# A change to a kernel

A Trainium2 kernel in raw Bass. Each change is traced through the code before it is run; then its result is given, and at the end why.

## The inputs

From the reference program:

~~~python
kernel_name = 'mk_xattn_ffn_d4_seqx_r8_f1ecb8'
~~~

The reference program's inputs, by name, type and shape:

~~~text
x: float32 [16, 64, 512]
ctx_4096: float32 [16, 64, 512]
L0_xattn_Wq: float32 [64, 64]
L0_xattn_bq: float32 [64]
L0_xattn_Wk: float32 [64, 64]
L0_xattn_bk: float32 [64]
L0_xattn_Wv: float32 [64, 64]
L0_xattn_bv: float32 [64]
L0_xattn_Wo: float32 [64, 64]
L0_xattn_bo: float32 [64]
L0_ffn_w_gate: float32 [256, 512]
L0_ffn_s_wgate: float32 [256]
L0_ffn_w_up: float32 [256, 512]
L0_ffn_s_wup: float32 [256]
L0_ffn_w_down: float32 [512, 256]
L0_ffn_s_wdown: float32 [512]
L0_ffn_inv_gate: float32 [512]
L0_ffn_inv_up: float32 [512]
L0_ffn_inv_inter: float32 [256]
L1_xattn_Wq: float32 [512, 4096]
L1_xattn_Wk: float32 [512, 1024]
L1_xattn_Wv: float32 [512, 1024]
L1_xattn_Wo: float32 [4096, 512]
L1_xattn_q_norm_w: float32 [128]
L1_xattn_k_norm_w: float32 [128]
L1_ffn_weight: float32 [512, 512]
L1_ffn_bias: float32 [512]
L2_xattn_Wq: float32 [512, 512]
L2_xattn_Wk: float32 [512, 128]
L2_xattn_Wv: float32 [512, 128]
L2_xattn_Wo: float32 [512, 512]
L2_ffn_A: float32 [64, 16, 512]
L2_ffn_B: float32 [64, 512, 16]
L2_ffn_Wr: float32 [64, 512]
L3_xattn_Wq: float32 [1536, 512]
L3_xattn_Wk: float32 [384, 512]
L3_xattn_Wv: float32 [384, 512]
L3_xattn_Wo: float32 [512, 1536]
L3_ffn_weight_q3: int32 [8192, 32]
L3_ffn_weight_ranges: float16 [8192, 2]
L3_ffn_bias: float16 [512]
~~~

## The kernel

This version passes the check below. Parts that the changes do not touch are left out, as marked.

~~~python
from contextlib import ExitStack
import numpy as np
import concourse.bass as bass
from concourse import mybir
F32 = mybir.dt.float32
F32R = mybir.dt.float32r
BF16 = mybir.dt.bfloat16
F16 = mybir.dt.float16
I32 = mybir.dt.int32
ALU = mybir.AluOpType
ACT = mybir.ActivationFunctionType
AX = mybir.AxisListType.X
ADD, SUB, MUL, MAX, MIN = ALU.add, ALU.subtract, ALU.mult, ALU.max, ALU.min
NT = 8
# ... lines 15 to 18 left out
BIG = 31448
def view(ap, offset, dims):
    return bass.AP(tensor=ap.tensor, offset=ap.offset + offset, ap=[list(ap.ap[0])] + [list(d) for d in dims])
# ... lines 22 to 25 left out
def pipeline(starts, stages, first=()):
    at = {s: i for i, s in enumerate(starts)}
    ks = sorted(reversed(range(len(stages))), key=lambda k: stages[k][0] not in first)
    for step in range(starts[-1] + len(stages)):
        out = []
        for k in ks:
            name, on = stages[k]
            u = at.get(step - k)
            if u is not None:
                i = on(u)
                if i is not None:
                    out.append((name, i))
        yield out
def every(u):
    return u
def stage_order():
    order = []
    def run(steps, *pipes):
        n = 0
        while steps is None or n < steps:
            for k, p in enumerate(pipes):
                got = next(p, None)
                if got is None:
                    if k == 0 and steps is None:
                        return
                else:
                    order.extend(got)
            n += 1
    def together(stages, *sides):
        for k in range(len(stages) + 1):
            for side, at in sides:
                if at == k:
                    run(1, side)
            if k < len(stages) and stages[k] is not None:
                order.append(stages[k])
    def unit_steps(n, stages):
        for step in range(n + max(late for _, late in stages)):
            yield [(name, step - late) if 0 <= step - late < n else None for name, late in stages]
# ... lines 64 to 76 left out
    l2_kv = pipeline(range(4), [("l2_kv", every)])
    l2 = ["l2_q", "l2_a", "l2_s", "l2_z", "l2_t", "l2_v", "l2_c"]
# ... lines 79 to 88 stand in the diff
    for step in range(4 * NT + 4):
        if step == 4 * NT + 3:
            order.append(("l1_begin", 0))
        together(next(att0), (ffn0, 4), (ffn0, 7))
    for _ in range(3):
# ... lines 94 to 97 left out
    for _ in range(4):
        together(next(att1), (ffn0, 3), (ffn0, 6), (ffn0, 9))
    order.append(("f1_begin", 0))
    for step, stages in enumerate(att1, 7):
# ... lines 102 to 113 left out
    for _ in range(4):
        got = next(pipe2)
        together(got, (ffn1, 0), (ffn1, min(3, len(got))))
# ... lines 117 to 129 stand in the diff
assert len(ORDER) == len(set(ORDER))
def psum_uses(stage, i):
# ... lines 132 to 147 left out
    if stage in ("f0_down", "l1_turn") and i == NT - 1:
        return [("p", (4,))]
    if stage in ("f0_gate", "f0_down") and i < NT - 1:
        return [("p", (6,))]
    if stage in ("f0_gate", "l1_turn"):
# ... lines 153 to 158 left out
        return [("q", (2,)), ("k", (3,))]
    if stage in ("l1_s", "l1_t", "l1_v"):
# ... lines 161 to 168 stand in the diff
    if stage == "l2_q":
        return [(r, sh) for r in range(4)]
    if stage in ("l2_a", "l2_v", "l2_c", "f2_turn", "f2_a", "f2_o", "l3_turn"):
# ... lines 172 to 174 left out
    if stage == "l2_t":
# ... lines 176 to 186 stand in the diff
        return [("p", (6 + i % 2,))]
# ... lines 188 to 194 left out
        self.bank, self.n = bank, n
def psum_table():
    rings, fillings, table = {}, [0] * 8, {}
    for stage, i in ORDER:
# ... lines 199 to 204 left out
PSUM = psum_table()
def layer_norms():
    stats, rows = {}, {}
    for stage, i in ORDER:
# ... lines 209 to 214 left out
        elif stage in ("f0_norm", "f1_norm") or stage.endswith("_rows") and stage != "l0_rows":
# ... lines 216 to 225 left out
    def wait_ge(self, sem, value):
        if value > self.met.get(sem.name, 0):
            self.e.wait_ge(sem, value)
            self.met[sem.name] = value
    def mark(self, ins):
        self.n += 1
        ins.then_inc(self.own, 1)
# ... lines 233 to 235 left out
        self.last, self.sent = None, {}
    def to(self, sem):
        self.sent[sem.name] = self.sent.get(sem.name, 0) + 1
        self.last = sem, self.sent[sem.name]
        return sem, 1
class Signals:
    pass
def build_program(nc, d, out):
    ctx = ExitStack()
    with ctx:
        def sb(name, shape, dt=F32):
            return ctx.enter_context(nc.sbuf_tensor(name, shape, dt))
        def sem(name):
            return ctx.enter_context(nc.semaphore(name))
        S = Signals()
        full = [sem(f"bank{b}_full") for b in range(8)]
        free = [sem(f"bank{b}_free") for b in range(8)]
        for use in PSUM.values():
            use.full, use.free = full[use.bank], free[use.bank]
        S.dve, S.act, S.pool = sem("dve_step"), sem("act_step"), sem("pool_step")
        S.mv, S.rstd, S.xn = sem("ln_stats"), sem("ln_rstd"), sem("ln_rows")
        S.zero, S.zp, S.two = sem("dve_constants"), sem("pool_constants"), sem("l0_wo_masked")
        S.cp, S.qx, S.band = sem("l0_windows"), sem("l0_q_masked"), sem("l0_band")
        S.exp0, S.rc0, S.pn0 = sem("l0_exp"), sem("l0_reciprocal"), sem("l0_probs")
        S.mg, S.qs, S.qg, S.qu = sem("f0_smoothed"), sem("f0_step"), sem("f0_q_gate"), sem("f0_q_up")
        S.sg, S.sx, S.it, S.mi, S.qi = (sem("f0_gate"), sem("f0_exp"), sem("f0_inter"), sem("f0_inter_smoothed"),
                                        sem("f0_q_inter"))
        S.x0f, S.cth, S.ctl = sem("f0_x"), sem("ctx_high"), sem("ctx_low")
# ... lines 264 to 270 stand in the diff
        S.mx4, S.xb = sem("mxfp4"), sem("x_bias")
        S.kx, S.e2, S.r2, S.p2 = sem("l2_k_masked"), sem("l2_exp"), sem("l2_reciprocal"), sem("l2_probs")
        S.nm, S.g2, S.w3f = sem("f2_max"), sem("f2_exp"), sem("f3_weight")
        D = Signals()
        D.x = [sem(f"d_row{t}") for t in range(NT)]
        D.cn = [sem(f"d_cn{k}") for k in range(2)]
        D.ident, D.nw, D.w0, D.f0, D.ct = sem("d_ident"), sem("d_nw"), sem("d_w0"), sem("d_f0"), sem("d_ct")
# ... lines 278 to 283 stand in the diff
            return banks[use.bank // 2][:, 512 * (use.bank % 2):512 * (use.bank % 2) + 512]
# ... lines 285 to 295 left out
        with ExitStack() as places:
            CXh, CXl = [places.enter_context(nc.sbuf_tensor(n, [128, 8192], F32R))[:, :] for n in ("CXh", "CXl")]
        CXf = [sb(n, [128, 8192])[:, :] for n in ("CXhf", "CXlf")]
        cT, LT = CXf[1], CXf[0]
        R0 = 0
        R1, RF, RW = R0 + 7224, R0 + 19512, R0 + 28376
        with ExitStack() as places:
            here = [0]
            def at(name, lo, n, dt=F32R):
                if lo > here[0]:
                    places.enter_context(nc.sbuf_tensor(f"before_{name}", [128, lo - here[0]], F32))
                here[0] = lo + n
                return places.enter_context(nc.sbuf_tensor(name, [128, n], dt))[:, :]
            woh, wol = at("woh", R1, 2048), at("wol", R1 + 2048, 2048)
            oh, ol = at("oh", R1 + 4096, 1024), at("ol", R1 + 5120, 1024)
            wqh, wql = at("wqh", R1 + 6144, 2048), at("wql", R1 + 8192, 2048)
            wkh, wkl = at("wkh", R1 + 10240, 1024), at("wkl", R1 + 11264, 1024)
            w2h, w2l = at("w2h", R0 + 27288, 1024), at("w2l", RW + 2048, 1024)
        with ExitStack() as places:
# ... lines 315 to 323 stand in the diff
            w3fh, w3fl = at("w3fh", R0 + 12384, 2048), at("w3fl", R0 + 14432, 2048)
        big = sb("big", [128, BIG])
        def carve(lo, hi):
            pos = [lo]
            def al(n, dt=F32):
                k = n if dt in (F32, I32) else (n + 1) // 2
                a = big[:, pos[0]:pos[0] + k]
                pos[0] += k
                assert pos[0] <= hi <= BIG, (pos[0], hi)
                return a if dt == F32 else a.bitcast(dt)
            return al
        def slots(al, n, size, dt=F32):
            return [al(size, dt) for _ in range(n)]
# ... lines 337 to 340 left out
        def x_tiles(part, c, t, n):
            return view(part, c * 2048 + t * 256 + 64, [[256, n], [1, 128]])
        def x_tile(part, t):
            return view(part, t * 256 + 64, [[2048, 4], [1, 128]])
        def kv_rows(part, c, b, n=1):
            return part[:, c * 2048 + b * 128:c * 2048 + b * 128 + 128 * n]
        def ctx_rows(part, c, half):
            return view(part, c * 2048 + half * 1024, [[256, 4], [192, 2], [1, 64]])
        def three(xh, xl, yh, yl):
            return (xh, yh), (xh, yl), (xl, yh)
# ... lines 351 to 353 left out
        al = carve(R0, R1 + 6144)
# ... lines 355 to 361 left out
        al = carve(R1 + 6144, R1 + 10240)
# ... lines 363 to 366 left out
        al = carve(RF, R0 + 22788)
# ... lines 368 to 372 left out
        al = carve(R0 + 22788, RW)
# ... lines 374 to 376 left out
        al = carve(RW, BIG)
        wq1, w1 = al(2048), al(1024)
        wo1 = [big[:, R1 + 2048:R1 + 4096]] + [big[:, RF:RF + 2048]] * 7
        al = carve(R0, R1)
# ... lines 381 to 384 left out
        al = carve(RF + 2048, R0 + 27288)
# ... lines 386 to 390 left out
        al = carve(RW, BIG)
        w2q, w2kv = al(2048).rearrange("p (c r n) -> p c r n", c=4, r=4), al(1024)
        al = carve(RF, RF + 520)
        M2, km = al(128), al(4)
        al = carve(R0, R0 + 9784)
# ... lines 396 to 398 left out
        al = carve(R0 + 12384, R0 + 17504)
        w2o = al(2048).rearrange("p (r n) -> p r n", r=4)
        K2, V2 = al(1024), al(2048)
        al = carve(R0 + 9784, R0 + 12384)
# ... lines 403 to 406 left out
        al = carve(RF + 520, RW)
        wa = quarters(al(4096))
# ... lines 409 to 432 stand in the diff
            return view(CXf[k // 2][r], h * 2048 + (2 * g - 2 + k % 2) * 256,
                        ([[256, n]] if n > 1 else []) + [[192, 2], [1, 64]])
        l0_done = PSUM["l0_out", 4 * NT - 1, "o"]
# ... lines 436 to 444 stand in the diff
            if kind == "l0":
                return PSUM["l0_project", 4 * t, "q"]
# ... lines 447 to 453 stand in the diff
                p = PSUM[kind + "_turn", t, "p"]
                xb = xn[:, XN[kind, t] % 2, :]
                on.wait_ge(S.xn, ROWS[kind, t] + 1)
# ... lines 457 to 461 left out
            def lt_ready(kind, t):
                u = PSUM[kind + "_turn", t, "p"]
                on.wait_ge(u.free, u.n + 1)
# ... lines 465 to 632 left out
            def weigh(p, turned, hd, v_of, pt):
                on.wait_ge(turned.free, turned.n + 1)
                on.wait_ge(p.free, p.n)
                for s in range(2):
# ... lines 637 to 650 stand in the diff
            def l1_t(i):
                turn_probs(PSUM["l1_t", i, "p"], i, E1[i % 2])
            def l1_v(i):
# ... lines 654 to 656 left out
            def l1_d(i):
                n = weight_turn(i)
                if n is not None:
                    on.wait_ge(S.mx4, n + 1)
# ... lines 661 to 667 stand in the diff
            def f1_mm(t):
# ... lines 669 to 766 left out
            def f2_b(t):
# ... lines 768 to 777 left out
            def f2_o(t):
# ... lines 779 to 783 left out
                on.wait_ge(p.free, p.n)
# ... lines 785 to 862 stand in the diff
                on.wait_ge(S.f3l, 4)
# ... lines 864 to 871 left out
            do = dict(begin=begin, l0_project=l0_project, l0_scores=l0_scores, l0_turn=l0_turn, l0_weigh=l0_weigh,
# ... lines 873 to 879 stand in the diff
                    do[stage](i)
                elif stage in ("l1_turn", "l2_turn", "f2_turn", "l3_turn", "f3_turn"):
                    turn(stage[:2], i)
        def vector_program(v):
# ... lines 884 to 936 left out
            def low_parts(lo, hi, raw, n, high, low, s):
                for j in range(n):
                    c = slice(512 * j, 512 * j + 512)
                    on.wait_ge(high, n * s + j + 1)
                    v.tensor_tensor(lo[:, c], raw[:, c], hi[:, c].bitcast(F32), SUB).then_inc(low, 1)
# ... lines 942 to 1203 left out
            def f2_h(t):
# ... lines 1205 to 1208 left out
                for n in range(2):
                    p = PSUM["f2_h", t, n]
                    on.wait_ge(p.full, p.n + 1)
                    v.tensor_tensor(hg[:, n * 512:n * 512 + 512].rearrange("p (g k) -> p g k", g=32),
                                    bank(p).rearrange("p (g k) -> p g k", g=32),
                                    bc(g5[t % 2][:, 32 * n:32 * n + 32], 16), MUL).then_inc(p.free, 1)
            def f2_o(t):
# ... lines 1216 to 1290 stand in the diff
            def f3_mm(t):
# ... lines 1292 to 1295 left out
            do = dict(begin=begin, l0_norm=l0_norm, l0_rows=l0_rows, l0_scores=l0_scores, l0_sum=l0_sum,
                      l0_out=l0_out, f0_quant=f0_quant, f0_quant_u=f0_quant_u, f0_gate=f0_gate,
# ... lines 1298 to 1304 stand in the diff
                elif (stage[:2], i) in SPLIT and stage.endswith("_turn"):
# ... lines 1306 to 1312 left out
        def scalar_program(a):
# ... lines 1314 to 1323 left out
            def high_parts(hi, raw, n, loaded, n_loaded, high):
                on.wait_ge(loaded, n_loaded)
                for j in range(n):
                    c = slice(512 * j, 512 * j + 512)
                    a.copy(hi[:, c], raw[:, c]).then_inc(high, 1)
# ... lines 1329 to 1546 left out
            def f2_a(t):
# ... lines 1548 to 1552 left out
            def f2_b(t):
# ... lines 1554 to 1556 left out
                for n in range(2):
                    p = PSUM["f2_b", t, n]
                    on.wait_ge(p.full, p.n + 1)
                    a.copy(hT[:, n * 512:n * 512 + 512], bank(p)).then_inc(p.free, 1)
# ... lines 1561 to 1633 stand in the diff
                elif stage in ("l1_turn", "l2_turn", "f2_turn", "l3_turn", "f3_turn"):
                    turn(stage[:2], i)
        def pool_program(g):
# ... lines 1637 to 1753 left out
            def l2_z(b):
                for rp in range(2):
# ... lines 1756 to 1758 left out
                    on.wait_ge(*on.last)
                    g.tensor_tensor(s3, s3, bc(r2[n % 2], 64), MUL).then_inc(*on.to(S.p2))
# ... lines 1761 to 1783 stand in the diff
                turned, x = PSUM["f3_turn", t, "p"], PSUM["l3_c", 24 + t, "p"]
                on.wait_ge(x.free, x.n + 1)
                on.wait_ge(S.w3f, 5)
# ... lines 1787 to 1789 left out
            do = dict(begin=begin, l0_norm=l0_norm, l0_project=l0_project, l0_sum=l0_sum, l0_out=l0_out, f0_norm=f0_norm,
                      f0_silu=f0_silu, f0_down=f0_down, l1_k=l1_k, l1_z=l1_z, f1_quant=f1_quant, l2_a=l2_a, l2_z=l2_z,
                      l3_z=l3_z, l3_c=l3_c, f3_mm=f3_mm)
# ... lines 1793 to 1797 left out
        def sync_program(s):
            on = Gate(s, None)
            def load(dst, src, landed):
                s.dma_start(dst, src).then_inc(landed, 16)
            def load_cn(t):
                cn, d_cn, _ = cn_place(t)
# ... lines 1804 to 1867 left out
            def l2_begin(_):
                on.wait_ge(l1_done.full, l1_done.n + 1)
                load(w2o, d["w2o"], D.w2o)
            def f2_begin(_):
# ... lines 1872 to 1878 left out
                load(w3kv, d["w3kv"], D.x3)
# ... lines 1880 to 1906 stand in the diff
            def end(_):
# ... lines 1908 to 1910 left out
                    s.dma_start(out[t], X[:, t, :]).then_inc(D.out, 16)
# ... lines 1912 to 1919 stand in the diff
        with nc.Block() as block:
# ... lines 1921 to 1941 left out
    order = np.arange(128).reshape(2, 2, 32).transpose(1, 0, 2).reshape(128)
# ... lines 1943 to 1989 left out
    w3 = np.zeros((4, 128, 3072), np.float32)
# ... lines 1991 to 1995 left out
    rg = i["L3_ffn_weight_ranges"].reshape(512, 16, 2)
# ... lines 1997 to 2014 left out
~~~

## The check

Each version is built for the chip and then run in the instruction-level simulator with its race detector on. The run must end, and the outputs must be finite and agree with the reference within bounds. A version can fail by a data race, a semaphore race, a deadlock, NaN or inf, wrong values, a read of memory that it has not written, or a refusal by the build. The simulator fills memory that was never written with NaN and refuses most reads of bytes that still belong to an earlier tile. The race detector takes semaphore waits and drains, with what follows from them, as order. Queue order serves between TensorE's matmuls and transposes, except in the row-tile case below; on another engine it does not order a compute instruction's write after an earlier compute instruction's read, whatever the distance. It also counts as data races, when nothing orders them, two engines on one PSUM bank and 32-partition quadrant, reads included; two matmuls from different row tiles of one tiling mode into one bank and quadrant; and two Pool instructions in which different Q7 cores both read or both write the same 16 partitions, the cores being counted from each operand's start partition. A wait on an engine's compute instruction covers its earlier compute instructions. Most reads of SBUF or PSUM bytes last written under another tensor's name are refused, padding included.

## Change 1, to the kernel above

~~~diff
--- before.py
+++ after.py
@@ -79,10 +79,11 @@
     f2 = ["f2_stats", "f2_rows", "f2_turn", "f2_a", "f2_h", "f2_b", "f2_o", "l3_stats", "l3_rows", "l3_turn"]
     pipe2 = pipeline(range(16), [("l2_q", early_odd)] + [(s, every) for s in l2[1:6]] + [("l2_c", odd)]
                      + [(s, odd) for s in f2], ("l2_z",))
-    pipe_kv = pipeline([0, 2, 4, 6, 7, 8, 9, 10], [("l3_kv", every)])
-    l3 = ["l3_q", "l3_a", "l3_z", "l3_t", "l3_v", "l3_c"]
+    kv = {0: [("l3_keys", 0)], 2: [("l3_values", b) for b in range(4)], 4: [("l3_keys", 1)],
+          6: [("l3_values", b) for b in range(4, 8)], 7: [("l3_keys", 2)], 8: [("l3_values", b) for b in range(8, 12)]}
+    l3 = [("l3_v", 2), ("l3_a", 0), ("l3_t", 1), ("l3_e", 0), ("l3_c", 3)]
+    att3 = unit_steps(4 * NT, l3)
     f3 = ["f3_stats", "f3_rows", "f3_turn", "f3_mm"]
-    att3 = pipeline(range(4 * NT), [(s, every) for s in l3], ("l3_z",))
     ffn3 = pipeline([2 * t + 1 for t in range(NT)], [(s, every) for s in f3])
     order.append(("begin", 0))
     att0, att1 = unit_steps(4 * NT, l0), unit_steps(8 * NT, l1)
@@ -117,13 +118,23 @@
     order.append(("f2_begin", 0))
     run(16 + 6 - 5, pipe2)
     order.append(("l3_begin", 0))
-    run(None, pipe2, pipe_kv)
-    run(None, pipe_kv)
+    for step, stages in enumerate(pipe2):
+        order.extend(stages + kv.get(step, []))
+    order.extend(("l3_q", j) for j in range(4))
     order.append(("l3_main", 0))
-    run(3 * NT + 5, att3)
-    for _ in range(10):
-        got = next(att3, [])
-        together(got, (ffn3, 0), (ffn3, min(3, len(got))))
+    order.extend([("l3_q", 4), ("l3_keys", 3)])
+    for step, stages in enumerate(att3):
+        if step < 4:
+            stages.insert(2, ("l3_values", 12 + step))
+        if step + 5 < 4 * NT:
+            stages.append(("l3_q", step + 5))
+        if step < 4 * NT:
+            stages.append(("l3_z", step))
+        if step < 27:
+            together(stages)
+        else:
+            together(stages, (ffn3, 0), (ffn3, len(stages)))
+    run(None, ffn3)
     order.append(("end", 0))
     return order
 ORDER = stage_order()
@@ -161,8 +172,12 @@
         return [("p", ({"l1_s": 4, "l1_t": 5, "l1_v": 6}[stage],))]
     if stage == "l1_d":
         return ([("w4", (3,))] if weight_turn(i) is not None else []) + [("p", (7,))]
-    if stage in ("f1_turn", "f1_mm", "l2_turn", "f3_turn", "f3_mm"):
+    if stage in ("f1_turn", "f1_mm", "l2_turn"):
         return [("p", (3,))]
+    if stage == "f3_turn":
+        return [("p", (0,))]
+    if stage == "f3_mm":
+        return [("p", (1, 3))]
     if stage == "l2_kv":
         return [("p", (0, 1))]
     sh = (0, 5, 6, 7)
@@ -176,11 +191,12 @@
         return [(0, (3,)), (1, (4,))]
     if stage in ("f2_h", "f2_b"):
         return [(0, sh), (1, sh)]
-    if stage == "l3_kv":
-        return ([(f"k{c}", (1, 2)) for c in range(3)] if i % 2 == 0
-                else [(f"v{b}", (3 + b % 2,)) for b in range(2 * i - 2, 2 * i + 2)])
+    if stage == "l3_keys":
+        return [(f"k{c}", (1, 2) if i < 3 else (2, 4)) for c in range(3)]
+    if stage == "l3_values":
+        return [("p", (3, 4) if i < 12 else (3,))]
     if stage == "l3_q":
-        return [(c, (0, 1)) for c in range(3)] if i % 4 == 0 else []
+        return [("p", (0, 1))] if i % 4 < 3 else []
     if stage in ("l3_a", "l3_t", "l3_v"):
         return [("p", ({"l3_a": 2, "l3_t": 4, "l3_v": 5}[stage],))]
     if stage == "l3_c":
@@ -264,7 +280,7 @@
         S.xh, S.ss, S.v, S.rr = sem("x_high"), sem("l1_squares"), sem("l1_v"), sem("l1_rms")
         S.wkh, S.wkl, S.w2h, S.w2l = sem("w1_high"), sem("w1_low"), sem("w2kv_high"), sem("w2kv_low")
         S.w3h, S.w3l, S.w3kh, S.w3kl = sem("w3_high"), sem("w3_low"), sem("w3kv_high"), sem("w3kv_low")
-        S.f3h, S.f3l, S.k3, S.q3 = sem("f3_high"), sem("f3_low"), sem("l3_k_heads"), sem("l3_q_heads")
+        S.f3h, S.f3l = sem("f3_high"), sem("f3_low")
         S.wo3h, S.wo3l, S.oh3 = sem("wo3_high"), sem("wo3_low"), sem("l3_out_high")
         S.wqh, S.wql, S.woh, S.wol = sem("wq_high"), sem("wq_low"), sem("wo_high"), sem("wo_low")
         S.m, S.r, S.pn, S.oh = sem("att_max"), sem("att_reciprocal"), sem("att_probs"), sem("att_out_high")
@@ -278,6 +294,8 @@
         D.wq1, D.wo1, D.kv1, D.w2q, D.mk = sem("d_wq1"), sem("d_wo1"), sem("d_kv1"), sem("d_w2q"), sem("d_masks")
         D.f1, D.x2, D.wb, D.w2o, D.f2, D.x3 = (sem("d_f1"), sem("d_x2"), sem("d_wb"), sem("d_w2o"), sem("d_f2"),
                                                sem("d_x3"))
+        D.k3 = sem("d_k3")
+        D.q3, D.o3 = [[sem(f"d_{n}3_{k}") for k in range(2)] for n in "qo"]
         D.wo3, D.w3, D.f3, D.out = sem("d_wo3"), sem("d_w3"), sem("d_f3"), sem("d_out")
         banks = [ctx.enter_context(nc.psum_tensor(f"pb{i}", [128, 1024], F32)) for i in range(4)]
         def bank(use):
@@ -315,9 +333,10 @@
             here = [0]
             w3h = at("w3h", R0 + 8192, 1536)
             w3kh = at("w3kh", R0 + 12384, 3072)
-            w3l = at("w3l", R0 + 16992, 1536)
-            woh3, wol3 = at("woh3", R0 + 20064, 1536), at("wol3", R0 + 22112, 1536)
-            oh3, ol3 = at("oh3", R0 + 24160, 768), at("ol3", R0 + 25184, 768)
+            w3l = at("w3l", R0 + 16480, 1536)
+            woh3, wol3 = at("woh3", R0 + 19552, 1536), at("wol3", R0 + 21088, 1536)
+            o3 = [at(f"o3_{k}", R0 + 24672 + 1024 * k, 1024) for k in range(2)]
+            oh3, ol3 = [[x[:, k:k + 512] for x in o3] for k in (0, 512)]
             w3kl = at("w3kl", RW, 3072)
         with ExitStack() as places:
             here = [0]
@@ -409,24 +428,24 @@
         wb = al(4096).rearrange("p (j n) -> p j n", j=8)
         al = carve(R0, R0 + 8192)
         K3a, V3 = al(2048), al(6144).rearrange("p (b n) -> p b n", b=16)
-        Q3 = carve(R0 + 9784, R0 + 11832)(2048)
-        rg = carve(R0 + 11832, R0 + 12384)(512)
+        Q3 = [big[:, R0 + 9784:R0 + 11832], big[:, R0 + 22624:R0 + 24672]]
         w3kv = big[:, RW:RW + 3072]
-        w3 = [big[:, R0 + 16992:R0 + 18528]] + [big[:, R0 + 18528:R0 + 20064]] * 3
-        wo3 = [big[:, R0 + 22112:R0 + 23648]] + [big[:, R0 + 26208:R0 + 27744]] * 3
+        w3 = [big[:, R0 + 16480:R0 + 18016]] + [big[:, R0 + 18016:R0 + 19552]] * 3
+        wo3 = [big[:, R0 + 21088:R0 + 22624]] + [big[:, R0 + 26720:R0 + 28256]] * 3
         al = carve(R0 + 28256, RW)
         m3, z3, r3 = slots(al, 2, 4), slots(al, 2, 4), slots(al, 2, 4)
         al = carve(RW, BIG)
-        E3, PT3 = slots(al, 2, 512), slots(al, 2, 512)
-        b3h, b3 = al(512, F16), al(512)
+        E3, PT3 = slots(al, 2, 512), [al(512), big[:, R0 + 11832:R0 + 12344]]
+        rg, b3h, b3 = al(512), al(512, F16), al(512)
         q3 = big[:, R0 + 14432:R0 + 16480].bitcast(I32)
         w3f = q3.bitcast(F32)
         mn, mx = [x.bitcast(F16) for x in CXf]
         def range_rows(part, c):
             return view(part, c * 4096 + 6 * 512, [[512, 2], [384, 2], [1, 128]])
+        last = slice(96, 128)
         def third(c):
             return slice(32 * c, 32 * c + 32)
-        def k3_rows(b, h, n=1, r=slice(0, 96)):
+        def k3_rows(b, h, n=1, r=slice(0, 128)):
             g, k = divmod(b, 4)
             if g == 0:
                 return K3a[r, h * 512 + k * 128:h * 512 + k * 128 + 128 * n]
@@ -436,9 +455,11 @@
         l1_done = PSUM["l1_d", 8 * NT - 1, "p"]
         l2_done = PSUM["l2_c", 7, "p"]
         f2_done = PSUM["f2_o", 7, "p"]
-        kv3_done = PSUM["l3_kv", 7, "v15"]
-        def project_use(j):
-            return PSUM["l1_d", j, "p"] if j < 64 else PSUM["l3_c", j - 64, "p"]
+        kv3_done = PSUM["l3_values", 15, "p"]
+        def q3_heads(n, r):
+            return Q3[n % 2][r].rearrange("p (b h q) -> p b h q", h=4, q=64)
+        def o3_parts(i, r, h):
+            return view(o3[i % 2][r], 128 * h, [[512, 2], [1, 128]]).bitcast(F32)
         def cn_place(t):
             return CPt[t % 2], D.cn[t % 2], 16 * (t // 2 + 1)
         def xn_user(kind, t):
@@ -447,7 +468,7 @@
             return PSUM[{"l1": "l1_turn", "l2": "l2_turn", "f2": "f2_turn", "l3": "l3_turn", "f3": "f3_turn"}[kind], t, "p"]
         def lt_user(kind, t):
             return {"l1": None, "l2": ("l1_k", 56 + t, "p"), "f2": ("l2_q", t // 2, 3), "l3": ("f2_h", t, 1),
-                    "f3": ("l3_q", 24 + t // 4 * 4, 2)}[kind]
+                    "f3": ("l3_q", 26 + t // 4 * 4, "p")}[kind]
         def tensor_program(pe):
             on = Gate(pe, None)
             def turn(kind, t):
@@ -637,14 +658,13 @@
                     a = pe.matmul(bank(p)[0:hd, s * 256:s * 256 + 256], v_of(s), pt[:, s * 256:s * 256 + 256],
                                   start=(s == 0), stop=True, skip_group_check=True)
                 a.then_inc(p.full, 1)
-            def project(p, o, size, k, parts):
+            def project(p, o, size, parts):
                 on.wait_ge(o.free, o.n + 1)
                 on.wait_ge(p.free, p.n)
                 n = 0
                 for c in range(size):
                     for x, y in three(*parts):
-                        lo = (size * k + c) * 128
-                        a = pe.matmul(bank(p), x[:, lo:lo + 128], y[:, 512 * c:512 * c + 512], start=(n == 0),
+                        a = pe.matmul(bank(p), x[:, 128 * c:128 * c + 128], y[:, 512 * c:512 * c + 512], start=(n == 0),
                                       stop=(n == 3 * size - 1))
                         n += 1
                 a.then_inc(p.full, 1)
@@ -661,7 +681,8 @@
                     on.wait_ge(S.zero, 1)
                     turn_b(PSUM["l1_d", i, "w4"], q4[n % 2])
                 on.wait_ge(S.wol, 4 * (i // NT) + 4)
-                project(PSUM["l1_d", i, "p"], PSUM["l1_v", i, "p"], 4, i % 2, (oh, ol, woh, wol))
+                k = slice(512 * (i % 2), 512 * (i % 2) + 512)
+                project(PSUM["l1_d", i, "p"], PSUM["l1_v", i, "p"], 4, (oh[:, k], ol[:, k], woh, wol))
             def f1_turn(t):
                 on.wait_ge(S.mx4, 4 + t + 1)
                 turn_b(PSUM["f1_turn", t, "p"], q4[t % 2])
@@ -785,78 +806,80 @@
                 for j in range(8):
                     a = pe.matmul(bank(p), hT[:, j * 128:j * 128 + 128], wb[:, j, :], start=(j == 0), stop=(j == 7))
                 a.then_inc(p.full, 1)
-            def l3_kv(i):
-                g = i // 2
+            def l3_keys(g):
                 lt_ready("l3", 2 * g)
                 lt_ready("l3", 2 * g + 1)
-                if i % 2 == 0:
-                    on.wait_ge(S.w3kl, 3)
-                    for k in range(3):
-                        p = PSUM["l3_kv", i, f"k{k}"]
-                        on.wait_ge(p.free, p.n)
-                        n = 0
-                        for c in range(4):
-                            for x, y in three(CXh, CXl, w3kh, w3kl):
-                                a = pe.matmul(bank(p), y[:, c * 384 + k * 128:c * 384 + k * 128 + 128],
-                                              kv_rows(x, c, 4 * g, 4), start=(n == 0), stop=(n == 11))
-                                n += 1
-                        a.then_inc(p.full, 1)
-                else:
-                    on.wait_ge(S.w3kl, 6)
-                    for b in range(4 * g, 4 * g + 4):
-                        p = PSUM["l3_kv", i, f"v{b}"]
-                        on.wait_ge(p.free, p.n)
-                        n = 0
-                        for c in range(4):
-                            for x, y in three(CXh, CXl, w3kh, w3kl):
-                                a = pe.matmul(bank(p)[:, 0:384], kv_rows(x, c, b), y[:, 1536 + c * 384:1920 + c * 384],
-                                              start=(n == 0), stop=(n == 11))
-                                n += 1
-                        a.then_inc(p.full, 1)
-            def l3_q(i):
-                h, t = divmod(i, NT)
-                if t % 4:
-                    return
+                on.wait_ge(S.w3kl, 3)
+                for k in range(3):
+                    p = PSUM["l3_keys", g, f"k{k}"]
+                    on.wait_ge(p.free, p.n)
+                    n = 0
+                    for c in range(4):
+                        for x, y in three(CXh, CXl, w3kh, w3kl):
+                            a = pe.matmul(bank(p), y[:, c * 384 + k * 128:c * 384 + k * 128 + 128],
+                                          kv_rows(x, c, 4 * g, 4), start=(n == 0), stop=(n == 11))
+                            n += 1
+                    a.then_inc(p.full, 1)
+            def l3_values(b):
+                p = PSUM["l3_values", b, "p"]
+                lt_ready("l3", b // 2)
+                on.wait_ge(S.w3kl, 6)
+                on.wait_ge(p.free, p.n)
+                n = 0
+                for c in range(4):
+                    for x, y in three(CXh, CXl, w3kh, w3kl):
+                        a = pe.matmul(bank(p)[:, 0:384], kv_rows(x, c, b), y[:, 1536 + c * 384:1920 + c * 384],
+                                      start=(n == 0), stop=(n == 11))
+                        n += 1
+                a.then_inc(p.full, 1)
+            def l3_q(j):
+                g, part = divmod(j, 4)
+                h, t = divmod(4 * g, NT)
                 on.wait_ge(S.w3l, 3 * h + 3)
                 for tt in range(t, t + 4):
                     lt_ready("l3", tt)
-                for k in range(3):
-                    p = PSUM["l3_q", i, k]
-                    on.wait_ge(p.free, p.n)
-                    n = 0
-                    for c in range(4):
-                        for x, y in three(CXh, CXl, w3h, w3l):
-                            a = pe.matmul(bank(p), y[:, c * 384 + k * 128:c * 384 + k * 128 + 128],
-                                          x_tiles(x, c, t, 4), start=(n == 0), stop=(n == 11))
-                            n += 1
-                    a.then_inc(p.full, 1)
+                for n in range(9 * part, 9 * part + 9):
+                    k, m = divmod(n, 12)
+                    c = m // 3
+                    p = PSUM["l3_q", 4 * g + k, "p"]
+                    x, y = three(CXh, CXl, w3h, w3l)[m % 3]
+                    if m == 0:
+                        on.wait_ge(p.free, p.n)
+                    a = pe.matmul(bank(p), y[:, c * 384 + k * 128:c * 384 + k * 128 + 128], x_tiles(x, c, t, 4),
+                                  start=(m == 0), stop=(m == 11))
+                    if m == 11:
+                        a.then_inc(p.full, 1)
             def l3_a(i):
                 h, t = divmod(i, NT)
-                p = PSUM["l3_a", i, "p"]
-                for c in (1, 2):
-                    q, k3 = PSUM["l3_q", i // 4 * 4, c], PSUM["l3_kv", 6, f"k{c}"]
+                p, k3 = PSUM["l3_a", i, "p"], PSUM["l3_keys", t // 2, f"k{h % 3}"]
+                for c in range(3):
+                    q = PSUM["l3_q", i // 4 * 4 + c, "p"]
                     on.wait_ge(q.free, q.n + 1)
-                    on.wait_ge(k3.free, k3.n + 1)
+                on.wait_ge(D.q3[i // 4 % 2], 48 * (i // 8 + 1))
+                on.wait_ge(k3.free, k3.n + 1)
+                if h == 3:
+                    on.wait_ge(D.k3, 16 * 39)
                 on.wait_ge(p.free, p.n)
                 for s in range(2):
                     for k in range(2):
                         c0 = (2 * (t % 4) + s) * 256 + k * 128
-                        a = pe.matmul(bank(p)[:, (2 * s + k) * 128:(2 * s + k) * 128 + 128], Q3[0:96, c0:c0 + 128],
-                                      k3_rows(2 * t + s, h), start=(s + k == 0),
-                                      stop=True, skip_group_check=True)
+                        a = pe.matmul(bank(p)[:, (2 * s + k) * 128:(2 * s + k) * 128 + 128],
+                                      Q3[i // 4 % 2][0:96, c0:c0 + 128], k3_rows(2 * t + s, h, 1, slice(0, 96)),
+                                      start=(s + k == 0), stop=True, skip_group_check=True)
                 a.then_inc(p.full, 1)
             def l3_t(i):
                 turn_probs(PSUM["l3_t", i, "p"], 64 + i, E3[i % 2])
             def l3_v(i):
                 h, t = divmod(i, NT)
-                for b in (14, 15):
-                    v3 = PSUM["l3_kv", 7, f"v{b}"]
+                for b in (2 * t, 2 * t + 1):
+                    v3 = PSUM["l3_values", b, "p"]
                     on.wait_ge(v3.free, v3.n + 1)
                 weigh(PSUM["l3_v", i, "p"], PSUM["l3_t", i, "p"], 96, lambda s: V3[:, 2 * t + s, h * 96:h * 96 + 96],
                       PT3[i % 2])
             def l3_c(i):
                 on.wait_ge(S.wo3l, 3 * (i // NT) + 3)
-                project(PSUM["l3_c", i, "p"], PSUM["l3_v", i, "p"], 3, i % 2, (oh3, ol3, woh3, wol3))
+                on.wait_ge(D.o3[i % 2], 48 * (i // 2 + 1))
+                project(PSUM["l3_c", i, "p"], PSUM["l3_v", i, "p"], 3, (oh3[i % 2], ol3[i % 2], woh3, wol3))
             def f3_mm(t):
                 p = PSUM["f3_mm", t, "p"]
                 lt_ready("f3", t)
@@ -873,7 +896,7 @@
                       l0_out=l0_out, f0_turn=f0_turn, f0_gate=f0_gate, f0_turn2=f0_turn2, f0_down=f0_down,
                       l1_q=l1_q, l1_k=l1_k, l1_b=l1_b, l1_s=l1_s, l1_t=l1_t, l1_v=l1_v, l1_d=l1_d, f1_turn=f1_turn, f1_mm=f1_mm,
                       l2_kv=l2_kv, l2_q=l2_q, l2_a=l2_a, l2_s=l2_s, l2_t=l2_t, l2_v=l2_v, l2_c=l2_c,
-                      f2_a=f2_a, f2_h=f2_h, f2_b=f2_b, f2_o=f2_o, l3_kv=l3_kv, l3_q=l3_q, l3_a=l3_a, l3_t=l3_t,
+                      f2_a=f2_a, f2_h=f2_h, f2_b=f2_b, f2_o=f2_o, l3_keys=l3_keys, l3_values=l3_values, l3_q=l3_q, l3_a=l3_a, l3_t=l3_t,
                       l3_v=l3_v, l3_c=l3_c, f3_mm=f3_mm)
             for stage, i in ORDER:
                 if stage in do:
@@ -1216,75 +1239,37 @@
                 add_x(t, PSUM["f2_o", t, "p"])
             def l3_begin(_):
                 low_parts(w3kl, w3kh, w3kv, 6, S.w3kh, S.w3kl, 0)
-            def l3_kv(i):
-                if i == 4:
+            def l3_keys(g):
+                if g == 2:
                     low_parts(w3l, w3h, w3[0], 3, S.w3h, S.w3l, 0)
+            def l3_values(b):
+                p = PSUM["l3_values", b, "p"]
                 on.wait_ge(l2_done.full, l2_done.n + 1)
-                if i % 2 == 0:
-                    g = i // 2
-                    if g:
-                        read = PSUM["l3_kv", i - 1, f"v{4 * g - 1}"]
-                        on.wait_ge(read.full, read.n + 1)
-                    for c in range(3):
-                        p = PSUM["l3_kv", i, f"k{c}"]
-                        on.wait_ge(S.k3, 3 * g + c + 1)
-                        on.wait_ge(p.full, p.n + 1)
-                        if g == 0:
-                            y = v.tensor_copy(k3_rows(0, 3, 4, third(c)), bank(p)[96:128, :])
-                        else:
-                            for s in range(2):
-                                y = v.tensor_copy(k3_rows(4 * g + 2 * s, 3, 2, third(c)),
-                                                  bank(p)[96:128, 256 * s:256 * s + 256]
-                                                  .rearrange("p (t w n) -> p t w n", t=2, w=2))
-                        y.then_inc(p.free, 1)
-                    return
-                for b in range(2 * i - 2, 2 * i + 2):
-                    p = PSUM["l3_kv", i, f"v{b}"]
-                    on.wait_ge(p.full, p.n + 1)
-                    v.tensor_copy(V3[:, b, :], bank(p)[:, 0:384]).then_inc(p.free, 1)
+                on.wait_ge(p.full, p.n + 1)
+                v.tensor_copy(V3[:, b, :], bank(p)[:, 0:384]).then_inc(p.free, 1)
             def l3_main(_):
                 low_parts(wol3, woh3, wo3[0], 3, S.wo3h, S.wo3l, 0)
-            def l3_q(i):
-                h, t = divmod(i, NT)
-                if t % 4:
-                    return
-                if i == 0:
-                    on.wait_ge(f2_done.full, f2_done.n + 1)
-                else:
-                    s = PSUM["l3_a", i - 1, "p"]
-                    on.wait_ge(s.full, s.n + 1)
-                for c in range(3):
-                    p = PSUM["l3_q", i, c]
-                    on.wait_ge(S.q3, 3 * (i // 4) + c + 1)
-                    on.wait_ge(p.full, p.n + 1)
-                    v.tensor_scalar(Q3[third(c)].rearrange("p (b h q) -> p b h q", h=4, q=64)[:, :, 3, :],
-                                    bank(p)[96:128, :].rearrange("p (b q) -> p b q", b=8), 96 ** -0.5, None,
-                                    MUL).then_inc(p.free, 1)
-                if t == 4 and h < 3:
-                    low_parts(w3l, w3h, w3[h + 1], 3, S.w3h, S.w3l, h + 1)
+            def l3_q(j):
+                g, part = divmod(j, 4)
+                if part == 3 and g % 2 and g < 7:
+                    low_parts(w3l, w3h, w3[g // 2 + 1], 3, S.w3h, S.w3l, g // 2 + 1)
             def l3_a(i):
                 row_max(PSUM["l3_a", i, "p"], 64 + i, PSUM["l3_a", i - 2, "p"] if i >= 2 else None, m3)
             def l3_z(i):
                 row_reciprocal(PSUM["l3_a", i, "p"], 64 + i, z3, r3)
             def l3_v(i):
-                p, k = PSUM["l3_v", i, "p"], 384 * (i % 2)
-                hi, lo = [x[:, k:k + 384].rearrange("p (h b q) -> p h b q", h=3, b=2) for x in (oh3, ol3)]
-                o = bank(p).rearrange("p (b h q) -> p h b q", b=2, h=4)
+                p = PSUM["l3_v", i, "p"]
+                hi, lo = [x[i % 2][0:96].rearrange("p (h b q) -> p b h q", h=4, b=2) for x in (oh3, ol3)]
                 on.wait_ge(S.oh3, i + 1)
-                for c in range(3):
-                    on.mark(v.tensor_copy(hi[96:128, c], o[third(c), 3]))
-                v.tensor_tensor(lo[0:96], o[0:96, 0:3], hi[0:96].bitcast(F32), SUB)
-                on.wait_ge(S.dve, on.n)
-                for c in range(3):
-                    y = v.tensor_tensor(lo[96:128, c], o[third(c), 3], hi[96:128, c].bitcast(F32), SUB)
-                y.then_inc(p.free, 1)
+                v.tensor_tensor(lo, bank(p)[0:96].rearrange("p (b h q) -> p b h q", b=2, h=4), hi.bitcast(F32),
+                                SUB).then_inc(p.free, 1)
             def l3_c(i):
                 h, t = divmod(i, NT)
                 add_x(t, PSUM["l3_c", i, "p"])
                 if t == NT - 1 and h < 3:
                     low_parts(wol3, woh3, wo3[h + 1], 3, S.wo3h, S.wo3l, h + 1)
-                if 8 <= i < 16 and i % 2 == 0:
-                    j = (i - 8) // 2
+                if 20 <= i < 24:
+                    j = i - 20
                     on.wait_ge(S.f3h, j + 1)
                     c = slice(512 * j, 512 * j + 512)
                     v.tensor_tensor(w3fl[:, c], w3f[:, c], w3fh[:, c].bitcast(F32), SUB).then_inc(S.f3l, 1)
@@ -1298,7 +1283,7 @@
                       f0_silu=f0_silu, f0_quant2=f0_quant2, f0_down=f0_down, l1_begin=l1_begin, l1_k=l1_k, l1_n=l1_n,
                       l1_b=l1_b, l1_s=l1_s, l1_z=l1_z, l1_v=l1_v, l1_d=l1_d, f1_norm=f1_norm, f1_quant=f1_quant,
                       f1_mm=f1_mm, l2_a=l2_a, l2_s=l2_s, l2_z=l2_z, l2_v=l2_v, l2_c=l2_c, f2_a=f2_a, f2_h=f2_h,
-                      f2_o=f2_o, l3_begin=l3_begin, l3_kv=l3_kv, l3_main=l3_main, l3_q=l3_q, l3_a=l3_a, l3_z=l3_z, l3_v=l3_v, l3_c=l3_c, f3_mm=f3_mm)
+                      f2_o=f2_o, l3_begin=l3_begin, l3_keys=l3_keys, l3_values=l3_values, l3_main=l3_main, l3_q=l3_q, l3_a=l3_a, l3_z=l3_z, l3_v=l3_v, l3_c=l3_c, f3_mm=f3_mm)
             for stage, i in ORDER:
                 if stage in do:
                     do[stage](i)
@@ -1561,73 +1546,67 @@
             def l3_begin(_):
                 on.wait_ge(l2_done.full, l2_done.n + 1)
                 high_parts(w3kh, w3kv, 6, D.x3, 16, S.w3kh)
-            def l3_kv(i):
-                if i == 4:
+            def l3_keys(g):
+                if g == 2:
                     high_parts(w3h, w3[0], 3, D.w3, 16, S.w3h)
-                if i % 2:
-                    return
-                g = i // 2
                 on.wait_ge(l2_done.full, l2_done.n + 1)
                 if g:
-                    read = PSUM["l3_kv", i - 1, f"v{4 * g - 1}"]
+                    read = PSUM["l3_values", 4 * g - 1, "p"]
                     on.wait_ge(read.full, read.n + 1)
                 for h in range(3):
-                    p = PSUM["l3_kv", i, f"k{h}"]
+                    p = PSUM["l3_keys", g, f"k{h}"]
                     on.wait_ge(p.full, p.n + 1)
                     if g == 0:
-                        y = a.copy(k3_rows(0, h, 4), bank(p)[0:96, :])
+                        y = a.copy(k3_rows(0, h, 4), bank(p))
                     else:
                         for s in range(2):
-                            y = a.copy(k3_rows(4 * g + 2 * s, h, 2), bank(p)[0:96, 256 * s:256 * s + 256]
+                            y = a.copy(k3_rows(4 * g + 2 * s, h, 2), bank(p)[:, 256 * s:256 * s + 256]
                                        .rearrange("p (t w n) -> p t w n", t=2, w=2))
-                    y.then_inc(S.k3, 1)
+                    y.then_inc(p.free, 1)
             def l3_main(_):
                 high_parts(woh3, wo3[0], 3, D.wo3, 16, S.wo3h)
-            def l3_q(i):
-                h, t = divmod(i, NT)
-                if t % 4:
+            def l3_q(j):
+                g, part = divmod(j, 4)
+                if part == 0:
                     return
+                p, c = PSUM["l3_q", j - 1, "p"], part - 1
                 on.wait_ge(f2_done.full, f2_done.n + 1)
-                if i:
-                    s = PSUM["l3_a", i - 1, "p"]
+                if g >= 2:
+                    s = PSUM["l3_a", 4 * g - 5, "p"]
                     on.wait_ge(s.full, s.n + 1)
-                for k in range(3):
-                    p = PSUM["l3_q", i, k]
-                    on.wait_ge(p.full, p.n + 1)
-                    a.activation(Q3[0:96].rearrange("p (b h q) -> p b h q", h=4, q=64)[:, :, k, :],
-                                 bank(p)[0:96, :].rearrange("p (b q) -> p b q", b=8), ACT.Copy,
-                                 scale=96 ** -0.5).then_inc(S.q3, 1)
-                if t == 4 and h < 3:
-                    high_parts(w3h, w3[h + 1], 3, D.w3, 16 * (h + 2), S.w3h)
-            def l3_a(i):
-                on.wait_ge(kv3_done.full, kv3_done.n + 1)
+                on.wait_ge(p.full, p.n + 1)
+                a.activation(q3_heads(g, slice(0, 128))[:, :, c, :], bank(p).rearrange("p (b q) -> p b q", b=8),
+                             ACT.Copy, scale=96 ** -0.5).then_inc(p.free, 1)
+                if part == 3 and g % 2 and g < 7:
+                    high_parts(w3h, w3[g // 2 + 1], 3, D.w3, 16 * (g // 2 + 2), S.w3h)
+            def l3_e(i):
                 exps(PSUM["l3_a", i, "p"], 64 + i, m3, E3[i % 2], z3, PSUM["l3_t", i - 2, "p"] if i >= 2 else None)
             def l3_t(i):
                 turn_probs(PSUM["l3_t", i, "p"], PT3[i % 2], PSUM["l3_v", i - 2, "p"] if i >= 2 else None)
             def l3_v(i):
-                p, k = PSUM["l3_v", i, "p"], 384 * (i % 2)
+                p = PSUM["l3_v", i, "p"]
                 if i >= 2:
                     w = PSUM["l3_c", i - 2, "p"]
                     on.wait_ge(w.full, w.n + 1)
                 on.wait_ge(p.full, p.n + 1)
-                a.copy(oh3[0:96, k:k + 384].rearrange("p (h b q) -> p h b q", h=3, b=2),
-                       bank(p)[0:96].rearrange("p (b h q) -> p h b q", b=2, h=4)[:, 0:3]).then_inc(S.oh3, 1)
+                a.copy(oh3[i % 2][0:96].rearrange("p (h b q) -> p b h q", h=4, b=2),
+                       bank(p)[0:96].rearrange("p (b h q) -> p b h q", b=2, h=4)).then_inc(S.oh3, 1)
             def l3_c(i):
                 h, t = divmod(i, NT)
                 if t == NT - 1 and h < 3:
                     w = PSUM["l3_c", i, "p"]
                     on.wait_ge(w.full, w.n + 1)
                     high_parts(woh3, wo3[h + 1], 3, D.wo3, 16 * (h + 2), S.wo3h)
-                if 8 <= i < 16 and i % 2 == 0:
-                    j = (i - 8) // 2
+                if 20 <= i < 24:
+                    j = i - 20
                     on.wait_ge(S.w3f, j + 1)
                     on.wait_ge(kv3_done.full, kv3_done.n + 1)
                     a.copy(w3fh[:, 512 * j:512 * j + 512], w3f[:, 512 * j:512 * j + 512]).then_inc(S.f3h, 1)
             do = dict(begin=begin, l0_project=l0_project, l0_scores=l0_scores, l0_turn=l0_turn, l0_weigh=l0_weigh,
                       f0_quant=f0_quant, f0_quant_u=f0_quant_u, f0_quant2=f0_quant2, f0_turn=f0_turn, f0_gate=f0_gate, f0_turn2=f0_turn2, l0_out=l0_out, l1_begin=l1_begin, l1_q=l1_q, l1_k=l1_k,
                       l1_b=l1_b, l1_s=l1_s, l1_t=l1_t, l1_v=l1_v, l1_d=l1_d, f1_turn=f1_turn, l2_kv=l2_kv,
-                      l2_q=l2_q, l2_s=l2_s, l2_t=l2_t, f2_a=f2_a, f2_b=f2_b, l3_begin=l3_begin, l3_kv=l3_kv, l3_main=l3_main, l3_q=l3_q,
-                      l3_a=l3_a, l3_t=l3_t, l3_v=l3_v, l3_c=l3_c)
+                      l2_q=l2_q, l2_s=l2_s, l2_t=l2_t, f2_a=f2_a, f2_b=f2_b, l3_begin=l3_begin, l3_keys=l3_keys, l3_main=l3_main, l3_q=l3_q,
+                      l3_e=l3_e, l3_t=l3_t, l3_v=l3_v, l3_c=l3_c)
             for stage, i in ORDER:
                 if stage in do:
                     do[stage](i)
@@ -1761,23 +1740,25 @@
             def l3_z(i):
                 probs(64 + i, E3[i % 2], r3)
             def l3_c(i):
-                if i < 8 and i % 2 == 0:
-                    c = slice(256 * i, 256 * i + 512)
+                if 4 <= i < 20:
+                    j, part = divmod(i - 4, 4)
+                    w = w3f[:, 512 * j:512 * j + 512]
+                    low = range_rows(mn, j)
                     on.wait_ge(D.f3, 288)
                     on.wait_ge(*on.last)
-                    g.tensor_copy(w3f[:, c], q3[:, c]).then_inc(*on.to(S.pool))
-                    on.wait_ge(*on.last)
-                    g.tensor_scalar(w3f[:, c], w3f[:, c], 1.0 / 7.0, None, MUL).then_inc(*on.to(S.pool))
-                    on.wait_ge(*on.last)
-                    g.tensor_tensor(rg.rearrange("p (t w n) -> p t w n", t=2, w=2), range_rows(mx, i // 2), range_rows(mn, i // 2),
-                                    SUB).then_inc(*on.to(S.pool))
-                    on.wait_ge(*on.last)
-                    g.tensor_tensor(w3f[:, c], w3f[:, c], rg, MUL).then_inc(*on.to(S.pool))
-                    on.wait_ge(*on.last)
-                    w4_ = w3f[:, c].rearrange("p (t w n) -> p t w n", t=2, w=2)
-                    g.tensor_tensor(w4_, w4_, range_rows(mn, i // 2), ADD).then_inc(*on.to(S.w3f))
-                if i == 8:
-                    on.wait_ge(D.f3, 288)
+                    if part == 0:
+                        g.tensor_copy(w, q3[:, 512 * j:512 * j + 512]).then_inc(*on.to(S.pool))
+                        on.wait_ge(*on.last)
+                        g.tensor_scalar(w, w, 1.0 / 7.0, None, MUL).then_inc(*on.to(S.pool))
+                    elif part == 1:
+                        g.tensor_tensor(rg.rearrange("p (t w n) -> p t w n", t=2, w=2), range_rows(mx, j), low,
+                                        SUB).then_inc(*on.to(S.pool))
+                    elif part == 2:
+                        g.tensor_tensor(w, w, rg, MUL).then_inc(*on.to(S.pool))
+                    else:
+                        w = w.rearrange("p (t w n) -> p t w n", t=2, w=2)
+                        g.tensor_tensor(w, w, low, ADD).then_inc(*on.to(S.w3f))
+                if i == 20:
                     on.wait_ge(*on.last)
                     g.tensor_copy(b3, b3h).then_inc(*on.to(S.w3f))
             def f3_mm(t):
@@ -1880,27 +1861,44 @@
             def l3_begin(_):
                 on.wait_ge(l2_done.full, l2_done.n + 1)
                 load(w3[0], d["w3"][0][:, 0:1536], D.w3)
+            def l3_keys(g):
+                for c in range(3):
+                    p = PSUM["l3_keys", g, f"k{c}"]
+                    on.wait_ge(p.free, p.n + 1)
+                    for b, n in [(0, 4)] if g == 0 else [(b, 1) for b in range(4 * g, 4 * g + 4)]:
+                        load(k3_rows(b, 3, n, third(c)), k3_rows(b, c, n, last), D.k3)
             def l3_main(_):
                 on.wait_ge(f2_done.full, f2_done.n + 1)
                 load(wo3[0], d["w3"][0][:, 1536:3072], D.wo3)
                 on.wait_ge(S.w3l, 3)
                 load(w3[1], d["w3"][1][:, 0:1536], D.w3)
-                on.wait_ge(kv3_done.full, kv3_done.n + 1)
-                load(q3, d["q3"], D.f3)
-                for c in range(4):
-                    for k in range(2):
-                        load(range_rows(mn, c)[:, :, k, :], d["mn"][:, c, k], D.f3)
-                        load(range_rows(mx, c)[:, :, k, :], d["mx"][:, c, k], D.f3)
-                load(b3h, d["b3"], D.f3)
-                on.wait_ge(S.wo3l, 3)
-                load(wo3[1], d["w3"][1][:, 1536:3072], D.wo3)
-            def l3_q(i):
-                h, t = divmod(i, NT)
-                if t == 4 and h < 2:
-                    on.wait_ge(S.w3l, 3 * (h + 2))
-                    load(w3[h + 2], d["w3"][h + 2][:, 0:1536], D.w3)
+            def l3_q(j):
+                g, part = divmod(j, 4)
+                if part == 0:
+                    return
+                p, c = PSUM["l3_q", j - 1, "p"], part - 1
+                on.wait_ge(p.free, p.n + 1)
+                load(q3_heads(g, third(c))[:, :, 3, :], q3_heads(g, last)[:, :, c, :], D.q3[g % 2])
+                if part == 3 and g % 2 and g < 5:
+                    on.wait_ge(S.w3l, 3 * (g // 2 + 2))
+                    load(w3[g // 2 + 2], d["w3"][g // 2 + 2][:, 0:1536], D.w3)
+            def l3_v(i):
+                p = PSUM["l3_v", i, "p"]
+                on.wait_ge(p.free, p.n + 1)
+                for c in range(3):
+                    load(o3_parts(i, last, c), o3_parts(i, third(c), 3), D.o3[i % 2])
             def l3_c(i):
                 h, t = divmod(i, NT)
+                if i == 0:
+                    on.wait_ge(S.wo3l, 3)
+                    load(wo3[1], d["w3"][1][:, 1536:3072], D.wo3)
+                    on.wait_ge(kv3_done.full, kv3_done.n + 1)
+                    load(q3, d["q3"], D.f3)
+                    for c in range(4):
+                        for k in range(2):
+                            load(range_rows(mn, c)[:, :, k, :], d["mn"][:, c, k], D.f3)
+                            load(range_rows(mx, c)[:, :, k, :], d["mx"][:, c, k], D.f3)
+                    load(b3h, d["b3"], D.f3)
                 if t == NT - 1 and h < 2:
                     on.wait_ge(S.wo3l, 3 * (h + 2))
                     load(wo3[h + 2], d["w3"][h + 2][:, 1536:3072], D.wo3)
@@ -1912,8 +1910,8 @@
                 on.wait_ge(D.out, 16 * NT)
                 s.nop()
             do = dict(begin=begin, l0_norm=l0_norm, l1_begin=l1_begin, l1_load=l1_load, l1_k=l1_k, l1_d=l1_d, f1_begin=f1_begin,
-                      l2_begin=l2_begin, f2_begin=f2_begin, l3_begin=l3_begin, l3_main=l3_main, l3_q=l3_q, l3_c=l3_c,
-                      end=end)
+                      l2_begin=l2_begin, f2_begin=f2_begin, l3_begin=l3_begin, l3_keys=l3_keys, l3_main=l3_main,
+                      l3_q=l3_q, l3_v=l3_v, l3_c=l3_c, end=end)
             for stage, i in ORDER:
                 if stage in do:
                     do[stage](i)
~~~

### Trace

1. Hunks in order.
- Order: `l3_kv` splits into `l3_keys` and `l3_values`. `att3` becomes `unit_steps` with v+2, a+0, t+1, e+0, c+3. `l3_q` runs 5 steps ahead.
- `psum_uses`: keys on (1,2), or (2,4) for g=3; values on (3,4), or (3,) from b=12; q on (0,1); f3_turn on 0; f3_mm on (1,3).
- Semaphores: `S.k3` and `S.q3` go; `D.k3`, `D.q3[2]`, `D.o3[2]` come.
- Layout: w3l, woh3, wol3 move; `o3_k` holds oh3|ol3; two Q3 slots; rg and PT3[1] move; `k3_rows` spans 128 rows.
- PE: `project` takes slices; q is issued 9 matmuls per part; new waits in l3_a, l3_v, l3_c.
- DVE: head-3 copies removed; one subtract in l3_v; w3f split at i=20..23.
- ACT: copies all 128 rows and frees the banks; `l3_e` replaces `l3_a` and drops the `kv3_done` wait.
- Pool: the w3f work spreads over i=4..20.
- SP: SBUF-to-SBUF DMAs regroup head 3 for K, Q and O; the f3 loads move to `l3_c(0)`.

2. Layout in words from R0. w3kh 12384–15456, w3l 16480–18016, w3[1..] 18016–19552, woh3 19552–21088, wol3 21088–22624, Q3[1] 22624–24672, o3 24672–26720, wo3[1..] 26720–28256, m3 from 28256. No overlap. RW = 28376. E3 takes 28376–29400, PT3[0] to 29912, rg to 30424, b3h (256 words) to 30680, b3 to 31192, under BIG = 31448. PT3[1] is 11832–12344, after Q3[0].

3. PE l3_q: parts cover n = 0–8, 9–17, 18–26, 27–35, and k finishes at n = 11, 23, 35, in parts 1, 2, 3. ACT at part p evacuates `PSUM["l3_q", j-1]`, k = part−1, finished in that same stage. Banks alternate 0,1,0; k=2 starts in part 2 and waits for k=0's free, given by ACT at part 1. No cycle. For l3_a(i) group i//4 needs j = i+3 at i%4 = 0, issued at step i−2 or in the prologue. Satisfied.

4. DMA counts. `D.k3`: 3 + 3·12 = 39 DMAs, waited at `16 * 39`, the full count. `D.q3[n%2]`: 3 per group, 48·(i//8+1) fits. Can later DMAs fill the count? Group g+2's DMAs follow ACT's copy, which waits on `l3_a(4g+3).full`, after PE passed the wait. Closed. `D.o3[i%2]`: the DMAs of i+2 follow DVE's free of l3_v(i+2), after ACT's copy, which waits on `l3_c(i).full`. Closed.

5. Does dropping `kv3_done` let E3 overwrite w3kl (RW..RW+3072) while PE still reads it? w3kl is the K/V weight, read by `l3_keys` and `l3_values` matmuls. Values use columns `1536 + c*384` up to 3072, words 29912–31448. Keys use columns 0–1536, words 28376–29912. E3 and PT3[0] cover exactly 28376–29912. The last keys stage, `l3_keys 3`, precedes step 0. `exps(l3_a 0)` must wait for the scores bank, and a wait on PE's l3_a(0) covers the earlier keys(3) matmuls. So E3 and PT3[0] overwrite only the finished half. This is why PT3[1] moved out.

6. rg, b3h, b3 lie in the values half. b3h is loaded after `on.wait_ge(kv3_done.full, ...)` on SP; rg and b3 are written by Pool after `D.f3` 288 = 18 DMAs (1+16+1). q3 (14432–16480) overlaps w3kh columns 2048 on, and is loaded behind the same wait. SP l3_c(0) stands at step 3; values 15 is inserted earlier in step 3 on PE. No cycle.

7. mn/mx loads land in CXf. `range_rows` offset is c·4096 + 3072 f16 = c·2048 + 1536 words, t∈{0,1} by 256 words, w by 192 words, 64 words each: words 1536–1600, 1728–1856, 1984–2048. These are the ctx rows of tiles 6 and 7. `kv_rows` b=12..15 reads words 1536–2048 of each chunk, finished at kv3_done. `x_tiles` reads only 64–192 within each 256. Closed.

8. K rows for g≥1 go into `CXf[k//2]` at tiles 2g−2, 2g−1, ctx strips, which are read by values of group g−1. ACT waits on `l3_values(4g−1).full`, and now writes 128 rows. Values 12–15 read tiles 6,7, and keys(3) writes tiles 4,5. Disjoint. The SP DMA writes h=3 rows 0–95 after `p.free`, hence after the same wait; it reads rows 96–127 just written under the CXf name. PE reads rows 0–95 only.

9. Names on o3. ACT writes `oh3[i%2][0:96]`, all 512 columns; DVE writes ol3 likewise; the DMA moves rows 32c.. of column block 3 to rows 96–127 of blocks 0–2, in both halves. `project` reads x[:, 0:384] over 128 rows, all written under `o3_k`. The DMA uses `.bitcast(F32)` on both sides, so no cast arises on HWDGE. Its result feeds an F32R matmul; whether the builder demands a rounded producer, the Trainium skill does not say. The DMA's read of block 3 precedes ACT's rewrite at i+2 via `D.o3` → l3_c(i) → `w.full`.

10. First writes over older tenants. wa and wb follow RF+520 = 20032: wa 20032–24128, wb 24128–28224. Q3[1] and o3 overlap them. ACT l3_q waits on `f2_done.full`, and o3's writers follow. woh3 is written after `D.wo3`, loaded behind f2_done. wo3[1] at 26720 likewise on SP. w3[0] at 16480 overlaps V2 (15456–17504), loaded behind l2_done. w3[1] at 18016 follows f2_done. PT3[1] lies in the layer-2/f2 region 9784–12384, where rg was; ACT has passed f2_done by then.

11. Q3 slot reuse. ACT for group g≥2 waits on `l3_a(4g−5)`, last reader of group g−2. The regroup DMA reading rows 96–127 of g−2 finished before l3_a via `D.q3`. ACT's c+1 write and the DMA for c touch different head columns. PE l3_a(4g−5) is at step 4g−5; ACT's first copy j=4g+1 at step 4g−4. Fine.

12. Weights. w3h is overwritten at part 3 of odd g after `p.full` of the last group. DVE's w3l overwrite follows S.w3h. At i=7, `l3_c` DVE `add_x` waits for the bank. Counts 3h+3 agree.

13. Banks. Keys(3) uses the ring (2,4), then l3_a takes 2 and l3_t takes 4; the per-bank fillings order them through `p.free`. One engine now evacuates each of keys and q. l3_v: ACT then DVE, ordered by `S.oh3`. f3_turn(0) on bank 0 comes at step 30; the last l3_q (j=31) is at step 26. `lt_user` gives 26 or 30, both valid keys (i%4 = 2); 30 completes at j=31. Tiles 0–3 were last read for h=3 in group 6, key 26. Correct. The body of `psum_table` is left out.

14. ffn3 timing. From step 27, two ffn steps per attention step. Tile t starts at ffn step 2t+1, the end of step 27+t, after `l3_c(24+t)` in step 27+t. Steps run to 34; `run(None, ffn3)` drains. Pool w3f increments at i = 7, 11, 15, 19, b3 at 20 gives 5; ACT and DVE use them at 20–23, ending at step 26. Each Pool part opens with `on.wait_ge(*on.last)`. Appending to `stages` is on a fresh list, and None entries are skipped.

15. Softmax slots. E3[i%2]: exps waits on l3_t(i−2); l3_z(i) ends step i, l3_t(i) follows in step i+1. On DVE `row_max(i)` and `row_reciprocal(i)` now come in the same step; those bodies are left out. l3_v(i) waits on values 2t, 2t+1; t=6 is at step 8, after step 3. l3_a waits on `k{h%3}` of keys t//2, and for h=3 on `D.k3`.

16. Weighing. Every count, slot and overlap traced closes on a printed line. The riskiest new access is E3 overwriting the keys half of w3kl without `kv3_done`, closed by keys(3) standing before l3_a(0) on PE and the 1536-column split. Residual risk sits in the F32 DMA into an F32R operand and in unseen helper waits. The forecast is a pass.

Verdict before the run: it passes the check (chance of passing: 62 in 100).

### Result

The version passed the check. It also gave the right result on a Trainium2 chip.

## Why change 1 passed

A near version read memory that it had not written, or went out of bounds:

~~~text
RuntimeError: Attempt to read data for sbuf tensor big (id: 52) accessed memory that's potentially conflicting with
  - oh3_0 (line 326, 
~~~

From that version to this one:

~~~diff
--- before.py
+++ after.py
@@ -336,8 +336,6 @@
             w3l = at("w3l", R0 + 16480, 1536)
             woh3, wol3 = at("woh3", R0 + 19552, 1536), at("wol3", R0 + 21088, 1536)
-            oh3, ol3 = [None, None], [None, None]
-            for k in range(2):
-                oh3[k] = at(f"oh3_{k}", R0 + 24672 + 1024 * k, 512)
-                ol3[k] = at(f"ol3_{k}", R0 + 25184 + 1024 * k, 512)
+            o3 = [at(f"o3_{k}", R0 + 24672 + 1024 * k, 1024) for k in range(2)]
+            oh3, ol3 = [[x[:, k:k + 512] for x in o3] for k in (0, 512)]
             w3kl = at("w3kl", RW, 3072)
         with ExitStack() as places:
@@ -462,5 +460,5 @@
             return Q3[n % 2][r].rearrange("p (b h q) -> p b h q", h=4, q=64)
         def o3_parts(i, r, h):
-            return view(big[r], R0 + 24672 + 1024 * (i % 2) + 128 * h, [[512, 2], [1, 128]])
+            return view(o3[i % 2][r], 128 * h, [[512, 2], [1, 128]]).bitcast(F32)
         def cn_place(t):
             return CPt[t % 2], D.cn[t % 2], 16 * (t // 2 + 1)
~~~

The fragile place is the new head-3 regroup in SP's `l3_v`: `load(o3_parts(i, last, c), o3_parts(i, third(c), 3), D.o3[i % 2])`. One DMA spans both 512-word halves of a slot with `[[512, 2], [1, 128]]`. It reads what ACT (`oh3`) and DVE (`ol3`) just wrote, and it writes rows 96–127 that `project` then reads. The rule comes from the check's statement: most reads of bytes last written under another tensor's name are refused.

In the near version the halves were separate tensors, `oh3_k` and `ol3_k`, and `o3_parts` addressed them through `big[r]`. The message names that pair: a read of `big` over memory tied to `oh3_0`. The reader is likely the first regroup DMA (i = 0, c = 0, `big` word 24672 + 384 = 25056), whose bytes ACT's copy last wrote as `oh3_0`. The message gives no instruction.

The passing version allocates one 1024-word `o3_k`, slices `oh3` and `ol3` from it, and builds `o3_parts` on `o3[i % 2][r]`. Writers, DMA and matmul therefore share one name. Both versions address the same words, 24672–26720, behind the same waits, so the near version would likely move the same bytes on a chip (not run).

The trace in hindsight. The forecast was right. Step 9 decided it: rows read by `project` are "all written under `o3_k`", and the DMA uses that name. Step 16 ranked the `E3` overwrite riskiest; the near version broke on the o3 names instead. Step 14 is false in "ACT and DVE use them at 20–23" after listing five `S.w3f` increments: of the two, only ACT waits on `S.w3f`, for 1–4; DVE waits on `S.f3h`; the fifth serves Pool. Step 13 is false in "f3_turn(0) on bank 0 comes at step 30": tile 0 turns at ffn step 3, which stands at the end of step 28; that is still after the last `l3_q` at step 26, so the conclusion holds. Steps 5, 12, 13, 14 and 15 rested on left-out lines (`exps`, `add_x`, `psum_table`, `probs`, `row_max`), so step 16's "closes on a printed line" claims too much. The result settles step 9's doubt: the F32 DMA into an F32R operand built and gave right values on the chip.

To carry over. When a change adds an SBUF-to-SBUF DMA over bytes that an engine wrote through an overlaid tensor, check that the DMA's source and destination views are built from the same tensor the writers and later readers use. If one DMA spans two parts, both parts must be slices of a single tensor, or the check refuses the read.
